# A change to a kernel

A Trainium2 kernel in raw Bass. Each change is traced through the code before it is run; then its result is given, and at the end why.

## The inputs

The reference program's inputs, by name, type and shape:

~~~text
L0_attn_x: float32 [8, 256, 128]
L0_attn_Wqa: float32 [128, 64]
L0_attn_Wqb: float32 [64, 128]
L0_attn_Wkva: float32 [128, 32]
L0_attn_Wkvb: float32 [32, 64]
L0_attn_Wout: float32 [128, 128]
L0_attn_bout: float32 [128]
L0_ffn_wqkv: float32 [2, 128, 1536]
L0_ffn_q_scale: float32 [2, 64]
L0_ffn_k_scale: float32 [2, 64]
L0_ffn_wo: float32 [2, 512, 128]
L0_ffn_ln_g: float32 [2, 128]
L0_ffn_ln_b: float32 [2, 128]
L0_ffn_w1: float32 [2, 128, 682]
L0_ffn_b1: float32 [2, 682]
L0_ffn_w2: float32 [2, 341, 128]
L0_ffn_b2: float32 [2, 128]
~~~

## The kernel

This version passes the check below. Parts that the changes do not touch are left out, as marked.

~~~python
import numpy as np
import concourse.bass as bass
from concourse import mybir
from contextlib import ExitStack
FP32 = mybir.dt.float32
BF16 = mybir.dt.bfloat16
ALU = mybir.AluOpType
ACT = mybir.ActivationFunctionType
AX = mybir.AxisListType
PARTS = 128
BATCH, SEQ, DIM = 8, 256, 128
TILES = SEQ // PARTS
A_HEADS, A_KV = 16, 4
A_D = DIM // A_HEADS
A_GROUP = A_HEADS // A_KV
A_QL, A_KVL = 64, 32
A_QK = A_HEADS + A_KV
A_SCALE = A_D ** -0.5
SPLIT = 3
A_STACK = SPLIT * SPLIT * A_D
A_COLS = PARTS // A_GROUP
DEPTH, HEADS, HD = 2, 8, 64
WINDOW = 64
INNER = HEADS * HD
PAIRS = HEADS // 2
QK_SCALE = 8.0
HID = int(DIM * 4 * 2 / 3)
HCH = [(c, min(PARTS, HID - c)) for c in range(0, HID, PARTS)]
NCH = len(HCH)
GROUPS = BATCH // 2
GT = 2 * TILES
EPS = 1e-5
TINY = 1e-24
NEG = -1e30
C_ID = 0
C_MA = C_ID + PARTS
# ... lines 37 to 39 left out
C_RA = C_MB1 + B1K
C_RB = C_RA + 2 * TILES * A_D
C_END = C_RB + 2 * TILES * 2 * HD
def shape_constants():
# ... lines 44 to 66 left out
    for n, (lo, hi) in enumerate(((cos, cos), (-sin, sin))):
        tab = np.concatenate([lo, hi], 1)
        both = np.stack([tab * np.tile(scale, 2), tab / np.tile(scale, 2)], 1).astype(f)
# ... lines 70 to 72 left out
ONE = 1
class Own:
    def __init__(self, eng, sem, per):
        self.eng, self.sem, self.per, self.n, self.base = eng, sem, per, 0, 0
    def begin(self, index):
        self.base, self.n = index * self.per, 0
    def end(self):
        assert self.n == self.per, (self.sem.name, self.n, self.per)
    def step(self, ins):
        self.n += 1
        ins.then_inc(self.sem, 1)
        self.eng.wait_ge(self.sem, self.base + self.n)
def build_program(nc, a, out):
    ctx = ExitStack()
    with ctx:
        def sb(name, shape, dt=FP32):
            return ctx.enter_context(nc.sbuf_tensor(name, shape, dt))
        def pb(name, shape, dt=FP32):
            return ctx.enter_context(nc.psum_tensor(name, shape, dt))
        def sem(name):
            return ctx.enter_context(nc.semaphore(name))
        const = sb("const", [PARTS, C_END])
        ident = const[:, C_ID:C_MA]
# ... lines 96 to 105 left out
        xT = sb("xT", [PARTS, BATCH, SEQ])
# ... lines 107 to 112 left out
        A_W = DIM + 2 * A_KV * A_D
# ... lines 114 to 141 left out
        z_a = sb("z_a", [PARTS, TILES, DIM])
# ... lines 143 to 189 left out
        bank = [pb(f"bank{i}", [PARTS, 1024]) for i in range(4)]
        ld_c, ld_x0, ld_x, ld_w = sem("ld_c"), sem("ld_x0"), sem("ld_x"), sem("ld_w")
        ld_att, ld_ffn, ld_m = sem("ld_att"), sem("ld_ffn"), sem("ld_m")
        st_out = sem("st_out")
        names = {}
        def S(name):
            if name not in names:
                names[name] = sem(name)
            return names[name]
        block = ctx.enter_context(nc.Block())
        def plain(eng):
            eng.sem_inc(S("plain"), 1)
        def full(i):
            return bank[i // 2][:, (i % 2) * 512:(i % 2) * 512 + 512]
        USES_Q = [(0, h, 4) for h in range(0, A_HEADS, 4)] + [(1, h, 2) for h in range(0, A_HEADS, 2)]
        NQ = len(USES_Q)
        USES_K = [u for h in range(0, A_HEADS, A_GROUP) for u in ((0, h, 2), (0, h + 2, 2), (1, h, 4))]
        NK = len(USES_K)
        STACKS = [(n, h0, min(8, A_QK - h0)) for n in range(TILES) for h0 in range(0, A_QK, 8)]
        NS = len(STACKS)
        M_LOADS = 16 * SPLIT
        USES_B = [(0, (0, 2, 4, 6)), (0, (1, 3, 5, 7)), (1, (0, 2)), (1, (1, 3)), (1, (4, 6)), (1, (5, 7))]
        NUB = len(USES_B)
        sc_b = [full(2), full(3), full(4)]
        pj = bank[0]
        pt_b = [full(5), full(6)]
        ov_b = full(7)
        def keys_b(qt):
            return PARTS if qt == 0 else B1K
        def p_slice_b(par, qt, h):
            return p_b0[par][:, h, :] if qt == 0 else p_b1[par][:, h, WINDOW:SEQ]
        def done(x, per, first):
            return per * x if first else per * (x - 1)
        lnf = [full(0), full(1)]
        up = [[full(2), full(3)], [full(4), full(5)]]
        down = full(6)
        @block.sync
        def _(e):
# ... lines 228 to 237 left out
            def load_layer(l, first=False):
# ... lines 239 to 252 left out
                for c, (h0, n) in enumerate(HCH):
                    e.dma_start(w2[0:n, c, :], w2l[:, h0:h0 + n, :].rearrange("o p n -> (o p) n")).then_inc(ld_ffn, 16)
                    for half in range(2):
                        col = half * HID + h0
# ... lines 257 to 270 left out
            with e.Fori(0, GROUPS) as g:
                e.wait_ge(S("last_done"), g + 1)
                e.dma_start(out[bass.ds(g * 2, 2), :, :].rearrange("b (t p) d -> p (b t) d", p=PARTS),
                            xl[:, bass.ds(g, 1), :, :].rearrange("p o t d -> p (o t) d")).then_inc(st_out, 16)
            e.wait_ge(st_out, 16 * GROUPS)
        FFN_LOADS = 1 + 3 * NCH + 3
        @block.tensor
        def _(t):
            for name in ("a_xnT a_qkv a_st a_sc a_mT a_p2 a_pv a_back a_oT a_y a_h0T b_qk b_vp b_trT b_sc b_pT b_pv b_y f_h f_ty f_up "
                         "f_down").split():
                t.sem_inc(S(name), ONE)
            t.wait_ge(ld_c, 16)
            t.wait_ge(ld_w, 16 * 6)
            t.transpose(full(0)[0:A_QL, 0:PARTS], wqa[:, :], ident)
            t.transpose(full(0)[0:A_KVL, PARTS:2 * PARTS], wkva[:, :], ident).then_inc(S("w_t"), 1)
            t.wait_ge(S("w_copied"), 2)
            t.matmul(full(1)[:, 0:DIM], wqaT[:, :], wqb[:, :], start=True, stop=True)
            t.matmul(full(1)[:, DIM:A_W], wkvaT[:, :], wkvb[:, :], start=True, stop=True).then_inc(S("w_prod"), 1)
            t.wait_ge(S("consts_cast"), 1)
            def a_norm_t(b):
                t.wait_ge(S("a_xn"), ONE + b + 1)
                t.wait_ge(S("a_st_out"), ONE + b * NS)
                for n in range(TILES):
                    m = t.transpose(full(7)[:, n * PARTS:(n + 1) * PARTS], xn[:, n, :], ident)
                m.then_inc(S("a_xnT"), 1)
            def a_proj(b):
                t.wait_ge(S("a_xnT_out"), ONE + b + 1)
                for n in range(TILES):
                    m = t.matmul(full(7)[:, n * A_W:(n + 1) * A_W], xnT[:, n * PARTS:(n + 1) * PARTS], w_a[:, :],
                                 start=True, stop=True)
                m.then_inc(S("a_qkv"), 1)
            def a_stack_t(b, k, first=False):
                n, h0, hs = STACKS[k]
                t.wait_ge(S("a_stack"), ONE + b * TILES + n + 1)
                if k > 1:
                    t.wait_ge(S("a_st_out"), ONE + b * NS + k - 1)
                elif k == 0 and not first:
                    t.wait_ge(S("a_h0T_out"), ONE + b - 2)
                dst = full(6 + k % 2).bitcast(BF16)
                for h in range(h0, h0 + hs):
                    m = t.transpose(dst[0:A_STACK, (h - h0) * PARTS:(h - h0 + 1) * PARTS],
                                    stack[:, n, h, :, :, :].rearrange("p i j d -> p (i j d)"), ident_h[:, :])
                m.then_inc(S("a_st"), 1)
            def a_scores_q(b, par, u):
                qt, h0, nh = USES_Q[u]
                nk = (qt + 1) * PARTS
                if u == 0:
                    t.wait_ge(S("a_st_out"), ONE + b * NS + NS)
                    t.wait_ge(S("a_mT_out"), ONE + b)
                if u >= 2:
                    t.wait_ge(S("a_mx"), ONE + b * NQ + u - 1)
                else:
                    t.wait_ge(S("a_mx"), ONE + b * NQ)
                dst = full(u % 2)
                for i in range(nh):
                    h = h0 + i
                    t.matmul(dst[:, i * nk:(i + 1) * nk], qkT_a[par][0:A_STACK, h, qt * PARTS:(qt + 1) * PARTS],
                             qkT_a[par][0:A_STACK, A_HEADS + h // A_GROUP, 0:nk], start=True, stop=False,
                             skip_group_check=True)
                t.matmul(dst.rearrange("p (h k) -> p h k", h=nh)[:, :, nk - PARTS:nk], ident_h[:, :],
                         mask_a[:, 0:nh, :], start=False, stop=True, skip_group_check=True).then_inc(S("a_sc"), 1)
            def a_turn_m(b):
                t.wait_ge(S("a_mp"), ONE + b + 1)
                plain(t)
                dst = full(0).bitcast(BF16)
                for n in range(TILES):
                    m = t.transpose(dst[0:SPLIT * A_HEADS, n * PARTS:(n + 1) * PARTS],
                                    m_part[:, n, :, :].rearrange("p i h -> p (i h)"), ident_h[:, :])
                m.then_inc(S("a_mT"), 1)
            def a_scores_k(b, par, u):
                kt, h0, nh = USES_K[u]
                q0 = kt * PARTS
                if u == 0:
                    t.wait_ge(ld_m, b * M_LOADS + M_LOADS)
                if u >= 2:
                    t.wait_ge(S("a_exp"), ONE + b * NK + u - 1)
                else:
                    t.wait_ge(S("a_exp"), ONE + b * NK)
                dst = full(2 + u % 2)
                t.matmul(dst, qkT_a[par][:, A_HEADS + h0 // A_GROUP, kt * PARTS:(kt + 1) * PARTS],
                         qkT_a[par][:, h0:h0 + nh, q0:SEQ], start=True, stop=False, skip_group_check=True)
                t.matmul(dst.rearrange("p (h q) -> p h q", h=nh)[:, :, 0:PARTS], mask_a[:, 0, :],
                         ident_4[:, 0:nh, :], start=False, stop=True, skip_group_check=True).then_inc(S("a_p2"), 1)
            def a_values(b, par, g):
                t.wait_ge(S("a_exp"), ONE + b * NK + 3 * g + 3)
                if g == 0:
                    t.wait_ge(S("a_v"), ONE + b + 1)
                    t.wait_ge(S("a_yin"), ONE + b)
                dst = full(4 + g // 2)[:, (g % 2) * SEQ:(g % 2 + 1) * SEQ]
                for kt in range(TILES):
                    for i in range(A_GROUP):
                        h = g * A_GROUP + i
                        src = pT_k0[:, h, :] if kt == 0 else pT_k1[:, h, :]
                        m = t.matmul(dst[i * A_COLS:(i + 1) * A_COLS, kt * PARTS:SEQ], v_a[par][:, kt, g, :], src,
                                     start=(kt == 0), stop=(kt == 1), tile_position=(0, i * A_COLS),
                                     skip_group_check=True)
                m.then_inc(S("a_pv"), 1)
            def a_turn_back(b):
                t.wait_ge(S("a_ov"), ONE + b * 2 + 2)
                for n in range(TILES):
                    for g in range(A_KV):
                        m = t.transpose(full(4 + n)[:, g * PARTS:(g + 1) * PARTS],
                                        ovT[:, g, n * PARTS:(n + 1) * PARTS], ident)
                m.then_inc(S("a_back"), 1)
            def a_turn_o(b):
                t.wait_ge(S("a_o"), ONE + b + 1)
                for n in range(TILES):
                    m = t.transpose(full(4)[:, n * PARTS:(n + 1) * PARTS], o_a[:, n, :], ident)
                m.then_inc(S("a_oT"), 1)
            def a_out(b):
                t.wait_ge(S("a_oT_out"), ONE + b + 1)
                for n in range(TILES):
                    m = t.matmul(full(4)[:, n * DIM:(n + 1) * DIM], oT_a[:, n * PARTS:(n + 1) * PARTS], wout[:, :],
                                 start=True, stop=True)
                m.then_inc(S("a_y"), 1)
            def a_h0(b):
                t.wait_ge(S("a_h0"), ONE + b + 1)
                for n in range(TILES):
                    m = t.transpose(full(6)[:, n * PARTS:(n + 1) * PARTS], z_a[:, n, :], ident)
                m.then_inc(S("a_h0T"), 1)
            def a_step(b, par, prev, one, two):
                nxt = 1 - par
                if two:
                    a_norm_t(b + 2)
                for u in range(NK):
                    a_scores_k(b, par, u)
                    if one:
                        a_scores_q(b + 1, nxt, u)
                    if two and u == 0:
                        a_proj(b + 2)
                    if u % 3 == 2 and u > 2:
                        a_values(b, par, u // 3 - 1)
                    if prev and u == 8:
                        a_h0(b - 1)
                if two:
                    a_stack_t(b + 2, 0)
                a_values(b, par, A_KV - 1)
                if two:
                    a_stack_t(b + 2, 1)
                a_turn_back(b)
                if one:
                    a_turn_m(b + 1)
                if two:
                    a_stack_t(b + 2, 2)
                a_turn_o(b)
                if two:
                    a_stack_t(b + 2, 3)
                a_out(b)
                if two:
                    a_stack_t(b + 2, 4)
                    a_stack_t(b + 2, 5)
            t.wait_ge(S("w_ready"), 2)
            a_norm_t(0)
            a_proj(0)
            for k in range(NS):
                a_stack_t(0, k, first=True)
            a_norm_t(1)
            a_proj(1)
            for u in range(NQ):
                a_scores_q(0, 0, u)
            a_turn_m(0)
            for k in range(NS):
                a_stack_t(1, k, first=True)
            a_step(0, 0, False, True, True)
            with t.Fori(0, (BATCH - 4) // 2) as j:
                a_step(2 * j + 1, 1, True, True, True)
                a_step(2 * j + 2, 0, True, True, True)
            a_step(BATCH - 3, 1, True, True, True)
            a_step(BATCH - 2, 0, True, True, False)
            a_step(BATCH - 1, 1, True, False, False)
            a_h0(BATCH - 1)
            def b_proj(i, n):
                if n == 0:
                    t.wait_ge(S("b_hT"), ONE + 2 * i + 2)
                    t.wait_ge(S("b_trT_out"), ONE + 4 * i)
                else:
                    t.wait_ge(S("b_rot"), ONE + 2 * i + 1)
                for c in range(2):
                    m = t.matmul(pj[:, c * INNER:(c + 1) * INNER], hT[:, n * PARTS:(n + 1) * PARTS],
                                 wqkv[:, c * INNER:(c + 1) * INNER], start=True, stop=True)
                m.then_inc(S("b_qk"), 1)
            def b_v(i):
                t.wait_ge(S("b_rot"), ONE + 2 * i + 2)
                for n in range(TILES):
                    m = t.matmul(pj[:, n * INNER:(n + 1) * INNER], hT[:, n * PARTS:(n + 1) * PARTS],
                                 wqkv[:, 2 * INNER:3 * INNER], start=True, stop=True)
                    m.then_inc(S("b_vp"), 1)
            def b_turn_qk(i, n):
                t.wait_ge(S("b_qkr"), ONE + 2 * i + n + 1)
                for c in range(2):
                    if n == 0:
                        t.wait_ge(S("b_v"), ONE + 2 * i + c + 1)
                    else:
                        t.wait_ge(S("b_trT_out"), ONE + 4 * i + c + 1)
                    for p in range(PAIRS):
                        m = t.transpose(pj[:, c * 512 + p * PARTS:c * 512 + (p + 1) * PARTS],
                                        rc[:, n, c, p * PARTS:(p + 1) * PARTS], ident)
                    m.then_inc(S("b_trT"), 1)
            def b_scores(x, par, u):
                qt, heads = USES_B[u]
                nk = keys_b(qt)
                if u == 0:
                    t.wait_ge(S("b_trT_out"), ONE + 4 * x + 4)
                t.wait_ge(S("b_exp"), ONE + x * NUB + (u - 2 if u >= 2 else 0))
                dst = sc_b[u % 3]
                mask = mask_b0[:, :, :] if qt == 0 else mask_b1[:, :, :]
# ... lines 477 to 486 left out
            def b_turn_p(i, par, h):
                t.wait_ge(S("b_p"), ONE + i * HEADS + h + 1)
                t.wait_ge(S("b_pT_act" if h % 2 == 0 else "b_pT_dve"), ONE + i * (HEADS // 2) + h // 2)
                dst = pt_b[h % 2]
                t.transpose(dst[:, 0:PARTS], p_b0[par][:, h, :], ident)
                for kb in range(2):
                    m = t.transpose(dst[:, (kb + 1) * PARTS:(kb + 2) * PARTS],
                                    p_b1[par][:, h, kb * PARTS:(kb + 1) * PARTS], ident)
                m.then_inc(S("b_pT"), 1)
# ... lines 496 to 511 left out
            def b_out(i):
                t.wait_ge(S("b_o"), ONE + 2 * i + 2)
                for p in range(PAIRS):
                    m = t.matmul(ov_b[:, 0:SEQ], wo[:, p, :], oT_b[:, p, :], start=(p == 0), stop=(p == PAIRS - 1))
                m.then_inc(S("b_y"), 1)
            def b_step(i, par, one, two):
                nxt = 1 - par
                if one:
# ... lines 520 to 552 left out
            def f_norm_t(i):
                t.wait_ge(S("f_hT"), ONE + 4 * i + 4)
                t.wait_ge(S("f_y"), ONE + i)
                for n in range(GT):
                    m = t.transpose(lnf[0][:, n * PARTS:(n + 1) * PARTS], hTf[:, n // TILES, (n % TILES) * PARTS:(n % TILES + 1) * PARTS], ident)
                m.then_inc(S("f_h"), 1)
            def f_back_t(i):
                t.wait_ge(S("f_y"), ONE + i + 1)
                t.wait_ge(S("f_yT"), ONE + i)
                for n in range(GT):
                    m = t.transpose(lnf[1][:, n * PARTS:(n + 1) * PARTS], yf[:, n, :], ident)
                m.then_inc(S("f_ty"), 1)
# ... lines 565 to 577 left out
            def f_down(i, c):
                h0, n = HCH[c]
                t.wait_ge(S("f_act"), ONE + i * NCH + c + 1)
                if c == 0:
                    t.wait_ge(S("f_x"), ONE + i)
                m = t.matmul(down[:, :], w2[0:n, c, :], act[0:n, c, :], start=(c == 0), stop=(c == NCH - 1))
                if c == NCH - 1:
                    m.then_inc(S("f_down"), 1)
            def f_body(i, more):
                f_up(i, 0)
                f_up(i, 1)
                if more:
                    f_norm_t(i + 1)
                f_up(i, 2)
                f_down(i, 0)
                f_down(i, 1)
                f_down(i, 2)
                if more:
                    f_back_t(i + 1)
            with t.Fori(0, DEPTH) as l:
                i0 = l * BATCH
                t.wait_ge(ld_att, l * 64 + 64)
                t.wait_ge(S("a_h0T_out"), ONE + BATCH)
                t.wait_ge(S("f_x"), ONE + l * GROUPS)
                b_proj(i0, 0)
# ... lines 603 to 630 left out
        def _(s):
# ... lines 632 to 634 left out
            s.wait_ge(S("w_t"), 1)
            s.activation(wqaT[:, :], full(0)[0:A_QL, 0:PARTS], ACT.Copy).then_inc(S("w_copied"), 1)
            s.activation(wkvaT[:, :], full(0)[0:A_KVL, PARTS:2 * PARTS], ACT.Copy).then_inc(S("w_copied"), 1)
            s.wait_ge(S("w_prod"), 1)
            s.activation(w_a[:, 0:DIM], full(1)[:, 0:DIM], ACT.Copy).then_inc(S("w_ready"), 1)
            s.activation(w_a[:, DIM:A_W].rearrange("p (c x) -> p c x", c=2),
                         full(1)[:, DIM:A_W].rearrange("p (x c) -> p c x", c=2), ACT.Copy).then_inc(S("w_ready"), 1)
            def a_xnT(b):
                s.wait_ge(S("a_xnT"), ONE + b + 1)
                s.wait_ge(S("a_qkv"), ONE + b)
                s.activation(xnT[:, :], full(7)[:, 0:SEQ], ACT.Copy).then_inc(S("a_xnT_out"), 1)
            def a_stack(b, n):
                s.wait_ge(S("a_parts"), ONE + b + 1)
                s.wait_ge(S("a_st"), ONE + b * NS)
                rows = A_HEADS * SPLIT
                s.activation(stack[:, n, 0:A_HEADS, :, :, :].rearrange("p h i j d -> p (h i) j d"),
                             parts[:, n, 0:A_HEADS, :, :].rearrange("p h i d -> p (h i) d").unsqueeze(2)
                             .broadcast_to([PARTS, rows, SPLIT, A_D]), ACT.Copy)
                s.activation(stack[:, n, A_HEADS:A_QK, :, :, :].rearrange("p h i j d -> p h i (j d)"),
                             parts[:, n, A_HEADS:A_QK, :, :].rearrange("p h j d -> p h (j d)").unsqueeze(2)
                             .broadcast_to([PARTS, A_KV, SPLIT, SPLIT * A_D]), ACT.Copy)\
                    .then_inc(S("a_stack"), 1)
            def a_stack_out(b, par, k, first=False):
                n, h0, hs = STACKS[k]
                s.wait_ge(S("a_st"), ONE + b * NS + k + 1)
                if k == 0 and not first:
                    s.wait_ge(S("a_p2"), ONE + (b - 1) * NK)
                src = full(6 + k % 2).bitcast(BF16)[0:A_STACK, 0:hs * PARTS].rearrange("p (h q) -> p h q", h=hs)
                s.activation(qkT_a[par][0:A_STACK, h0:h0 + hs, n * PARTS:(n + 1) * PARTS], src, ACT.Copy)\
                    .then_inc(S("a_st_out"), 1)
            def a_mT_out(b, first=False):
                s.wait_ge(S("a_mT"), ONE + b + 1)
                if not first:
                    s.wait_ge(ld_m, b * M_LOADS)
                s.activation(mT[:, :], full(0).bitcast(BF16)[0:SPLIT * A_HEADS, 0:SEQ], ACT.Copy)\
                    .then_inc(S("a_mT_out"), 1)
            def a_exp(b, u):
                kt, h0, nh = USES_K[u]
                s.wait_ge(S("a_p2"), ONE + b * NK + u + 1)
                if u == 0:
                    s.wait_ge(S("a_pv"), ONE + b * A_KV)
                dst = pT_k0[:, h0:h0 + nh, :] if kt == 0 else pT_k1[:, h0:h0 + nh, :]
                s.activation(dst.rearrange("p h q -> p (h q)"), full(2 + u % 2), ACT.Exp, scale=A_SCALE)\
                    .then_inc(S("a_exp"), 1)
            def a_ov(b, k):
                s.wait_ge(S("a_pv"), ONE + b * A_KV + 2 * k + 2)
                s.wait_ge(S("a_back"), ONE + b)
                s.activation(ovT[:, 2 * k:2 * k + 2, :].rearrange("p g q -> p (g q)"), full(4 + k), ACT.Copy)\
                    .then_inc(S("a_ov"), 1)
            def a_oT(b):
                s.wait_ge(S("a_oT"), ONE + b + 1)
                s.wait_ge(S("a_y"), ONE + b)
                s.activation(oT_a[:, :], full(4)[:, 0:SEQ], ACT.Copy).then_inc(S("a_oT_out"), 1)
            def a_h0T(b):
                s.wait_ge(S("a_h0T"), ONE + b + 1)
                s.activation(xT[:, bass.ds(b, 1), :].rearrange("p o s -> p (o s)"), full(6)[:, 0:SEQ], ACT.Copy)\
                    .then_inc(S("a_h0T_out"), 1)
            def a_step(b, par, prev, one, two):
                if two:
                    a_xnT(b + 2)
                for u in range(NK):
                    a_exp(b, u)
                    if prev and u == 8:
                        a_h0T(b - 1)
                    if two and u in (7, 8):
                        a_stack(b + 2, u - 7)
                    if u == 10:
                        a_ov(b, 0)
                if two:
                    a_stack_out(b + 2, par, 0)
                a_ov(b, 1)
                if two:
                    a_stack_out(b + 2, par, 1)
                if one:
                    a_mT_out(b + 1)
                if two:
                    a_stack_out(b + 2, par, 2)
                a_oT(b)
                if two:
                    for k in range(3, NS):
                        a_stack_out(b + 2, par, k)
            s.wait_ge(S("a_rows"), 1)
            a_xnT(0)
            for n in range(TILES):
                a_stack(0, n)
            for k in range(NS):
                a_stack_out(0, 0, k, first=True)
            a_xnT(1)
            for n in range(TILES):
                a_stack(1, n)
            a_mT_out(0, first=True)
            for k in range(NS):
                a_stack_out(1, 1, k, first=True)
            a_step(0, 0, False, True, True)
            with s.Fori(0, (BATCH - 4) // 2) as j:
# ... lines 730 to 733 left out
            a_step(BATCH - 1, 1, True, False, False)
            a_h0T(BATCH - 1)
            def b_hT(i, b):
                s.wait_ge(S("b_vp"), ONE + 2 * i)
                src = xT[:, bass.ds(b, 1), :].rearrange("p o s -> p (o s)")
                s.activation(hT[0:64, :], src[0:64, :], ACT.Copy).then_inc(S("b_hT"), 1)
                s.activation(hT[64:128, 1:SEQ], src[64:128, 0:SEQ - 1], ACT.Copy).then_inc(S("b_hT"), 1)
            def b_sq(i, n):
                s.wait_ge(S("b_qk"), ONE + 2 * i + n + 1)
                s.wait_ge(S("b_ss"), ONE + 2 * i + n)
                s.activation(sq[:, :, :].rearrange("p c n -> p (c n)"), pj[:, :], ACT.Square).then_inc(S("b_sq"), 1)
            def b_v(x, par, first=False):
                for n in range(TILES):
                    s.wait_ge(S("b_vp"), ONE + 2 * x + n + 1)
                    if n == 0:
                        s.wait_ge(S("b_pv"), ONE + done(x, PAIRS, first))
                    s.activation(v_b[par][:, n, :], pj[:, n * INNER:(n + 1) * INNER], ACT.Copy).then_inc(S("b_v"), 1)
            def b_qkT(x, par, n, first=False):
                for c in range(2):
                    s.wait_ge(S("b_trT"), ONE + 4 * x + 2 * n + c + 1)
                    if n == 0 and c == 0:
                        s.wait_ge(S("b_sc"), ONE + done(x, NUB, first))
                    s.activation(qkT[par][:, c, :, n * PARTS:(n + 1) * PARTS],
                                 pj[:, c * 512:(c + 1) * 512].rearrange("p (a q) -> p a q", a=PAIRS),
                                 ACT.Copy).then_inc(S("b_trT_out"), 1)
            def b_exp(x, par, u, first=False):
                qt, heads = USES_B[u]
                s.wait_ge(S("b_sc"), ONE + x * NUB + u + 1)
                s.wait_ge(S("b_nm"), ONE + x * NUB + u + 1)
                if u == 0:
                    s.wait_ge(S("b_pT"), ONE + done(x, HEADS, first))
                nk = keys_b(qt)
                for n, h in enumerate(heads):
                    m = s.activation(p_slice_b(par, qt, h), sc_b[u % 3][:, n * nk:(n + 1) * nk], ACT.Exp,
                                     bias=nm_b[par][:, qt, h:h + 1], scale=r_q8[par][:, qt, h:h + 1],
                                     accum_out=sum_b[par][:, qt, h:h + 1])
                m.then_inc(S("b_exp"), 1)
            def b_pT_out(i, h):
                s.wait_ge(S("b_pT"), ONE + i * HEADS + h + 1)
                if h >= 4:
                    s.wait_ge(S("b_pv"), ONE + i * PAIRS + h // 2 - 1)
                s.activation(pT_b[:, h % 4, :], pt_b[h % 2][:, 0:PARTS + SEQ], ACT.Copy).then_inc(S("b_pT_act"), 1)
            def b_o(i, k):
                s.wait_ge(S("b_pv"), ONE + i * PAIRS + 2 * k + 2)
                s.wait_ge(S("b_y"), ONE + i)
                s.activation(oT_b[:, 2 * k:2 * k + 2, :], ov_b[:, :].rearrange("p (a q) -> p a q", a=2), ACT.Copy)\
                    .then_inc(S("b_o"), 1)
            def b_step(i, b, par, one, two):
                nxt = 1 - par
                b_pT_out(i, 0)
# ... lines 784 to 808 left out
            def f_hT(i, g):
                s.wait_ge(S("f_h"), ONE + i)
                src = xT[:, bass.ds(g * 2, 2), :]
                for n in range(2):
                    s.activation(hTf[0:64, n, :], src[0:64, n, :], ACT.Copy).then_inc(S("f_hT"), 1)
                    s.activation(hTf[64:128, n, 1:SEQ], src[64:128, n, 0:SEQ - 1], ACT.Copy).then_inc(S("f_hT"), 1)
            def f_yT(i):
                s.wait_ge(S("f_ty"), ONE + i + 1)
                s.wait_ge(S("f_up"), ONE + i * (2 * NCH))
                s.activation(yfT[:, :], lnf[1], ACT.Identity, bias=ln_b[:, 0:1], scale=ln_g[:, 0:1])\
                    .then_inc(S("f_yT"), 1)
            def f_gate(i, c):
                h0, n = HCH[c]
                s.wait_ge(S("f_up"), ONE + i * (2 * NCH) + 2 * c + 1)
                s.wait_ge(S("f_act"), ONE + i * NCH)
                s.activation(gate[0:n, c, :], up[0][c % 2][0:n, :], ACT.Gelu, bias=b1[0:n, 1, c:c + 1])\
                    .then_inc(S("f_gate"), 1)
            def f_body(i, g, more):
                if more:
                    f_hT(i + 1, g + 1)
                for c in range(NCH):
                    f_gate(i, c)
                if more:
                    f_yT(i + 1)
            with s.Fori(0, DEPTH) as l:
                i0 = l * BATCH
                s.wait_ge(S("b_zero"), 2)
                s.wait_ge(S("f_x"), ONE + l * GROUPS)
                s.wait_ge(S("a_h0T_out"), ONE + BATCH)
                b_hT(i0, 0)
                b_sq(i0, 0)
# ... lines 840 to 862 left out
        def _(v):
# ... lines 864 to 887 left out
            def bcast_heads(x, n, h, d):
                return x.unsqueeze(2).broadcast_to([PARTS, n, h, d])
            def a_stats(k, b0, b1):
                v.wait_ge(ld_x if k else ld_x0, 16)
                for b in range(b0, b1):
                    for n in range(TILES):
# ... lines 894 to 902 left out
            def a_norm(b):
                one = bass.ds(b, 1)
                v.wait_ge(S("a_xnT"), ONE + b)
                for n in range(TILES):
                    m = v.tensor_scalar(xn[:, n, :], x_all[:, one, n, :].rearrange("p o d -> p (o d)"),
                                        mv[:, one, n, 0], rs1[:, one, n], ALU.subtract, ALU.mult)
                m.then_inc(S("a_xn"), 1)
            def a_rope(b):
                v.wait_ge(S("a_qkv"), ONE + b + 1)
                v.wait_ge(S("a_v"), ONE + b)
                qkv = full(7)[:, 0:TILES * A_W].rearrange("p (t w) -> p t w", t=TILES)
                w = A_QK * A_D
                qk = qkv[:, :, 0:w].rearrange("p t (h d) -> p t h d", d=A_D)
                v.tensor_tensor(rope_c[:, :, :, :], qk, bcast_heads(cos_a, TILES, A_QK, A_D), ALU.mult)
                for k in range(2):
                    v.tensor_tensor(rope_s[:, :, :, k::2], qk[:, :, :, 1 - k::2],
                                    bcast_heads(sin_a[:, :, k::2], TILES, A_QK, A_D // 2), ALU.mult)
                v.tensor_copy(v_new[:, :, :], qkv[:, :, w:A_W]).then_inc(S("a_rope"), 1)
            def a_split(b):
                own_x.begin(b)
                v.wait_ge(S("a_rope"), ONE + b + 1)
                v.wait_ge(S("a_stack"), ONE + b * TILES)
                own_x.step(v.tensor_tensor(rest[:, :, :, :], rope_c[:, :, :, :], rope_s[:, :, :, :], ALU.add))
                for i in range(SPLIT - 1):
                    own_x.step(v.tensor_copy(parts[:, :, :, i, :], rest[:, :, :, :]))
                    last = i == SPLIT - 2
                    m = v.tensor_tensor(parts[:, :, :, i + 1, :] if last else rest[:, :, :, :], rest[:, :, :, :],
                                        parts[:, :, :, i, :], ALU.subtract)
                    if last:
                        m.then_inc(S("a_parts"), 1)
                    else:
                        own_x.step(m)
                own_x.end()
            def a_max(b, u):
                qt, h0, nh = USES_Q[u]
                v.wait_ge(S("a_sc"), ONE + b * NQ + u + 1)
                if u == 0:
                    v.wait_ge(S("a_mp"), ONE + b)
                v.tensor_reduce(mx_a[:, qt, h0:h0 + nh], full(u % 2).rearrange("p (h k) -> p h k", h=nh),
                                AX.X, ALU.max).then_inc(S("a_mx"), 1)
            def a_split_m(b):
                own_m.begin(b)
                v.wait_ge(S("a_mx"), ONE + b * NQ + NQ)
                v.wait_ge(S("a_mT"), ONE + b)
                own_m.step(v.tensor_scalar(m_part[:, :, 0, :], mx_a[:, :, :], -1.0, None, ALU.mult))
                own_m.step(v.scalar_tensor_tensor(out=m_left[:, :, :], in0=mx_a[:, :, :], scalar=-1.0,
                                                  in1=m_part[:, :, 0, :], op0=ALU.mult, op1=ALU.subtract))
                own_m.step(v.tensor_copy(m_part[:, :, 1, :], m_left[:, :, :]))
                v.tensor_tensor(m_part[:, :, 2, :], m_left[:, :, :], m_part[:, :, 1, :], ALU.subtract)\
                    .then_inc(S("a_mp"), 1)
            def a_o(b):
                v.wait_ge(S("a_back"), ONE + b + 1)
                both = bank[2][:, :].rearrange("p (t h c) -> p t h c", t=TILES, c=A_COLS)
                v.reciprocal(inv_a[:, :, :], both[:, :, :, A_D]).then_inc(S("a_inv"), 1)
                v.wait_ge(S("a_inv"), ONE + b + 1)
                v.wait_ge(S("a_oT"), ONE + b)
                v.tensor_tensor(o_a[:, :, :].rearrange("p t (h d) -> p t h d", d=A_D), both[:, :, :, 0:A_D],
                                inv_a[:, :, :].unsqueeze(3).broadcast_to([PARTS, TILES, A_HEADS, A_D]), ALU.mult)\
                    .then_inc(S("a_o"), 1)
            def a_stats_of(b, k, src):
                for n in range(TILES):
                    m = v.bn_stats(st2[:, n, :], src[:, n, :])
                own_t.step(m)
                plain(v)
                for n in range(TILES):
                    m = v.bn_aggr(mv2[:, n, :], st2[:, n, :])
                own_t.step(m)
                v.tensor_scalar(ve2[:, :], mv2[:, :, 1], EPS, None, ALU.add).then_inc(S("a_ve2"), 1)
            def a_y(b):
                own_t.begin(b)
                v.wait_ge(S("a_y"), ONE + b + 1)
                v.tensor_tensor(y_a[:, :, :], full(4)[:, 0:TILES * DIM].rearrange("p (t d) -> p t d", t=TILES),
                                bout[:, :].unsqueeze(1).broadcast_to([PARTS, TILES, DIM]), ALU.add)\
                    .then_inc(S("a_yin"), 1)
                v.wait_ge(S("a_yin"), ONE + b + 1)
                a_stats_of(b, 0, y_a)
            def a_x1(b):
                v.wait_ge(S("a_rs2"), ONE + 2 * b + 1)
                v.wait_ge(S("a_h0T"), ONE + b)
                for n in range(TILES):
                    m = v.tensor_scalar(y_a[:, n, :], y_a[:, n, :], mv2[:, n, 0:1], rs2[:, n:n + 1],
                                        ALU.subtract, ALU.mult)
                own_t.step(m)
                x1 = x_all[:, bass.ds(b, 1), :, :].rearrange("p o t d -> p (o t) d")
                own_t.step(v.tensor_tensor(z_a[:, :, :], y_a[:, :, :], x1, ALU.add))
                a_stats_of(b, 1, z_a)
                own_t.step(v.tensor_tensor(x1, y_a[:, :, :], x1, ALU.add))
            def a_h0(b):
                v.wait_ge(S("a_rs2"), ONE + 2 * b + 2)
                for n in range(TILES):
                    m = v.tensor_scalar(z_a[:, n, :], z_a[:, n, :], mv2[:, n, 0:1], rs2[:, n:n + 1],
                                        ALU.subtract, ALU.mult)
                m.then_inc(S("a_h0"), 1)
                own_t.end()
            def a_step(b, prev, one, two):
                def maxima(u0, u1):
                    if one:
                        for u in range(u0, u1):
                            a_max(b + 1, u)
                if two:
                    a_norm(b + 2)
                if prev:
                    a_y(b - 1)
                maxima(0, 2)
                if two:
                    a_rope(b + 2)
                maxima(2, 3)
                if prev:
                    a_x1(b - 1)
                maxima(3, 5)
                if two:
                    a_split(b + 2)
                maxima(5, 7)
                if prev:
                    a_h0(b - 1)
                maxima(7, NQ)
                if one:
                    a_split_m(b + 1)
                a_o(b)
            v.wait_ge(S("half"), 1)
            a_stats(0, 0, 1)
            v.wait_ge(S("a_rs"), 1)
            a_norm(0)
            a_rope(0)
            a_split(0)
            a_stats(1, 1, BATCH)
            v.wait_ge(S("a_rs"), 2)
            a_norm(1)
            a_rope(1)
            a_split(1)
            for u in range(NQ):
                a_max(0, u)
            a_split_m(0)
# ... lines 1036 to 1041 left out
            a_x1(BATCH - 1)
            a_h0(BATCH - 1)
            def l_tables(l):
                v.wait_ge(ld_att, l * 64 + 64)
                v.wait_ge(S("b_rot"), ONE + l * (BATCH * TILES))
                for n in range(TILES):
                    v.tensor_tensor(tab_c[:, n, :, :], rot_raw[:, 0, n, :, :], scales[:, :, :], ALU.mult)
                    for k in range(2):
                        o = slice(k * (HD // 2), (k + 1) * (HD // 2))
                        p = slice((1 - k) * (HD // 2), (2 - k) * (HD // 2))
                        m = v.tensor_tensor(tab_s[:, n, :, o], rot_raw[:, 1, n, :, o], scales[:, :, p], ALU.mult)
                m.then_inc(S("b_tab"), 1)
                v.wait_ge(S("b_tab"), ONE + l + 1)
            def b_norms(i, n):
                v.wait_ge(S("b_sq"), ONE + 2 * i + n + 1)
                v.wait_ge(S("b_r"), ONE + 2 * i)
                v.tensor_reduce(ss[:, n, :], sq[:, :, :].rearrange("p c (h d) -> p (c h) d", d=HD), AX.X, ALU.add)\
                    .then_inc(S("b_ss"), 1)
                v.wait_ge(S("b_ss"), ONE + 2 * i + n + 1)
                v.tensor_scalar(ss[:, n, :], ss[:, n, :], TINY, None, ALU.max).then_inc(S("b_n2"), 1)
# ... lines 1062 to 1075 left out
            def b_r8(x, par, first=False):
                v.wait_ge(S("b_r"), ONE + 2 * x + 2)
                v.wait_ge(S("b_exp"), ONE + done(x, NUB, first))
                v.tensor_scalar(r_q8[par][:, :, :], r_qk[:, :, 0:HEADS], QK_SCALE, None, ALU.mult)\
                    .then_inc(S("b_r8"), 1)
            def b_max(x, par, u):
                qt, heads = USES_B[u]
                nk = keys_b(qt)
                v.wait_ge(S("b_sc"), ONE + x * NUB + u + 1)
                hs = slice(heads[0], heads[-1] + 1, 2)
                v.tensor_reduce(mx_b[par][:, qt, hs],
                                sc_b[u % 3][:, 0:len(heads) * nk].rearrange("p (h k) -> p h k", k=nk),
                                AX.X, ALU.max).then_inc(S("b_mx"), 1)
                v.wait_ge(S("b_mx"), ONE + x * NUB + u + 1)
                v.scalar_tensor_tensor(out=nm_b[par][:, qt, hs], in0=mx_b[par][:, qt, hs], scalar=-1.0,
                                       in1=r_q8[par][:, qt, hs], op0=ALU.mult, op1=ALU.mult).then_inc(S("b_nm"), 1)
            def b_probs(i, par, k):
                v.wait_ge(S("b_exp"), ONE + i * NUB + (4 if k == 0 else 6))
                h0 = 4 * k
                v.reciprocal(inv_b[par][:, :, h0:h0 + 4], sum_b[par][:, :, h0:h0 + 4]).then_inc(S("b_inv"), 1)
                v.wait_ge(S("b_inv"), ONE + 2 * i + k + 1)
                for h in range(h0, h0 + 4):
                    for qt in range(2):
                        m = v.tensor_scalar(p_slice_b(par, qt, h), p_slice_b(par, qt, h),
                                            inv_b[par][:, qt, h:h + 1], None, ALU.mult)
                    m.then_inc(S("b_p"), 1)
            def b_pT_out(i, h):
                v.wait_ge(S("b_pT"), ONE + i * HEADS + h + 1)
                if h >= 4:
                    v.wait_ge(S("b_pv"), ONE + i * PAIRS + h // 2 - 1)
                v.tensor_copy(pT_b[:, h % 4, :], pt_b[h % 2][:, 0:PARTS + SEQ]).then_inc(S("b_pT_dve"), 1)
            def b_x(i, b):
                v.wait_ge(S("b_y"), ONE + i + 1)
                x = xT[:, bass.ds(b, 1), :].rearrange("p o s -> p (o s)")
                v.tensor_tensor(x, ov_b[:, 0:SEQ], x, ALU.add).then_inc(S("b_x"), 1)
            def b_step(i, b, par, one, two):
                nxt = 1 - par
                b_probs(i, par, 0)
# ... lines 1114 to 1140 left out
            def f_stats(i):
                v.wait_ge(S("f_h"), ONE + i + 1)
                for n in range(GT):
                    m = v.bn_stats(stf[:, n, :], lnf[0][:, n * PARTS:(n + 1) * PARTS])
                m.then_inc(S("f_st"), 1)
                v.wait_ge(S("f_st"), ONE + i + 1)
                plain(v)
                for n in range(GT):
                    m = v.bn_aggr(mvf[:, n, :], stf[:, n, :])
                m.then_inc(S("f_mv"), 1)
                v.wait_ge(S("f_mv"), ONE + i + 1)
                v.tensor_scalar(vef[:, :], mvf[:, :, 1], EPS, None, ALU.add).then_inc(S("f_ve"), 1)
            def f_norm(i):
                v.wait_ge(S("f_rs"), ONE + i + 1)
                v.wait_ge(S("f_ty"), ONE + i)
                for n in range(GT):
                    m = v.tensor_scalar(yf[:, n, :], lnf[0][:, n * PARTS:(n + 1) * PARTS], mvf[:, n, 0:1],
                                        rsf[:, n:n + 1], ALU.subtract, ALU.mult)
                m.then_inc(S("f_y"), 1)
            def f_act(i, c):
                h0, n = HCH[c]
                v.wait_ge(S("f_up"), ONE + i * (2 * NCH) + 2 * c + 2)
                v.wait_ge(S("f_gate"), ONE + i * NCH + c + 1)
                v.wait_ge(S("f_down"), ONE + i)
                v.scalar_tensor_tensor(out=act[0:n, c, :], in0=up[1][c % 2][0:n, :], scalar=b1[0:n, 0, c:c + 1],
                                       in1=gate[0:n, c, :], op0=ALU.add, op1=ALU.mult).then_inc(S("f_act"), 1)
            def f_x(i, g):
                v.wait_ge(S("f_down"), ONE + i + 1)
                x = xT[:, bass.ds(g * 2, 2), :].rearrange("p o s -> p (o s)")
                v.scalar_tensor_tensor(out=x, in0=down[:, :], scalar=b2[:, 0:1], in1=x, op0=ALU.add, op1=ALU.add)\
                    .then_inc(S("f_x"), 1)
            def f_body(i, g, more):
                f_act(i, 0)
                f_act(i, 1)
                if more:
                    f_stats(i + 1)
                f_act(i, 2)
                if more:
                    f_norm(i + 1)
                f_x(i, g)
# ... lines 1181 to 1228 left out
        def _(g):
# ... lines 1230 to 1232 left out
            def a_rs(k, b0, b1):
                g.wait_ge(S("a_ve"), k + 1)
                w = (b1 - b0) * TILES
                g.tensor_tensor(rs1[:, b0:b1, :].rearrange("p b t -> p (b t)"),
                                ve[:, b0:b1, :].rearrange("p b t -> p (b t)"), minus_half[:, 0:w], ALU.pow)\
                    .then_inc(S("a_rs"), 1)
            def a_v(b, par, first=False):
                g.wait_ge(S("a_rope"), ONE + b + 1)
                if not first:
                    g.wait_ge(S("a_pv"), ONE + (b - 1) * A_KV)
                plain(g)
                g.tensor_copy(v_a[par][:, :, :, 0:A_D], v_new[:, :, :].rearrange("p t (h d) -> p t h d", d=A_D))\
                    .then_inc(S("a_v"), 1)
            def a_rs2(b):
                for k in range(2):
                    g.wait_ge(S("a_ve2"), ONE + 2 * b + k + 1)
                    g.tensor_tensor(rs2[:, :], ve2[:, :], minus_half[:, 0:TILES], ALU.pow).then_inc(S("a_rs2"), 1)
            def a_step(b, par, prev, one):
                if one:
                    a_v(b + 1, 1 - par)
                if prev:
                    a_rs2(b - 1)
# ... lines 1255 to 1264 left out
            def b_norm(i, n):
                g.wait_ge(S("b_n2"), ONE + 2 * i + n + 1)
                g.wait_ge(S("b_r8"), ONE + i)
                g.tensor_tensor(r_qk[:, n, :], ss[:, n, :], minus_half[:, :], ALU.pow).then_inc(S("b_r"), 1)
                g.wait_ge(S("b_rot"), ONE + 2 * i + n + 1)
                g.tensor_tensor(rc[:, n, :, :], rc[:, n, :, :], rs[:, n, :, :], ALU.add).then_inc(S("b_add"), 1)
                g.wait_ge(S("b_add"), ONE + 2 * i + n + 1)
                k = rc[:, n, 1, :].rearrange("p (h d) -> p h d", d=HD)
                g.tensor_tensor(k, k, r_qk[:, n, HEADS:2 * HEADS].unsqueeze(2).broadcast_to([PARTS, HEADS, HD]),
                                ALU.mult).then_inc(S("b_qkr"), 1)
# ... lines 1275 to 1284 left out
_INS = ["L0_attn_x", "L0_attn_Wqa", "L0_attn_Wqb", "L0_attn_Wkva", "L0_attn_Wkvb", "L0_attn_Wout", "L0_attn_bout",
        "L0_ffn_wqkv", "L0_ffn_q_scale", "L0_ffn_k_scale", "L0_ffn_wo", "L0_ffn_ln_g", "L0_ffn_ln_b", "L0_ffn_w1",
        "L0_ffn_b1", "L0_ffn_w2", "L0_ffn_b2"]
def kernel(**inputs):
# ... lines 1289 to 1294 left out
    for name in _INS:
        x = _np.ascontiguousarray(inputs[name])
        arrays[f"in_{name}_dram"] = x
        args[name] = nc.dram_tensor(f"in_{name}_dram", x.shape, _mybir.dt.from_np(x.dtype), kind="ExternalInput").ap()
    arrays["consts_dram"] = shape_constants()
    args["consts"] = nc.dram_tensor("consts_dram", arrays["consts_dram"].shape, _mybir.dt.float32,
                                    kind="ExternalInput").ap()
    out = nc.dram_tensor("out_dram", (BATCH, SEQ, DIM), _mybir.dt.float32, kind="ExternalOutput").ap()
# ... lines 1303 to 1306 left out
~~~

## The check

Each version is built for the chip and then run in the instruction-level simulator with its race detector on. The run must end, and the outputs must be finite and agree with the reference within bounds. A version can fail by a data race, a semaphore race, a deadlock, NaN or inf, wrong values, a read of memory that it has not written, or a refusal by the build. The simulator fills memory that was never written with NaN and refuses most reads of bytes that still belong to an earlier tile. The race detector takes semaphore waits and drains, with what follows from them, as order. Queue order serves between TensorE's matmuls and transposes, except in the row-tile case below; on another engine it does not order a compute instruction's write after an earlier compute instruction's read, whatever the distance. It also counts as data races, when nothing orders them, two engines on one PSUM bank and 32-partition quadrant, reads included; two matmuls from different row tiles of one tiling mode into one bank and quadrant; and two Pool instructions in which different Q7 cores both read or both write the same 16 partitions, the cores being counted from each operand's start partition. A wait on an engine's compute instruction covers its earlier compute instructions. Most reads of SBUF or PSUM bytes last written under another tensor's name are refused, padding included.

## Change 1, to the kernel above

~~~diff
--- before.py
+++ after.py
@@ -205,7 +205,7 @@
         NQ = len(USES_Q)
         USES_K = [u for h in range(0, A_HEADS, A_GROUP) for u in ((0, h, 2), (0, h + 2, 2), (1, h, 4))]
         NK = len(USES_K)
-        STACKS = [(n, h0, min(8, A_QK - h0)) for n in range(TILES) for h0 in range(0, A_QK, 8)]
+        STACKS = [(n, h0, min(8, A_QK - h0)) for h0 in range(0, A_QK, 8) for n in range(TILES)]
         NS = len(STACKS)
         M_LOADS = 16 * SPLIT
         USES_B = [(0, (0, 2, 4, 6)), (0, (1, 3, 5, 7)), (1, (0, 2)), (1, (1, 3)), (1, (4, 6)), (1, (5, 7))]
@@ -299,24 +299,26 @@
                     m = t.matmul(full(7)[:, n * A_W:(n + 1) * A_W], xnT[:, n * PARTS:(n + 1) * PARTS], w_a[:, :],
                                  start=True, stop=True)
                 m.then_inc(S("a_qkv"), 1)
-            def a_stack_t(b, k, first=False):
+            def a_stack_t(b, k):
                 n, h0, hs = STACKS[k]
                 t.wait_ge(S("a_stack"), ONE + b * TILES + n + 1)
                 if k > 1:
                     t.wait_ge(S("a_st_out"), ONE + b * NS + k - 1)
-                elif k == 0 and not first:
-                    t.wait_ge(S("a_h0T_out"), ONE + b - 2)
+                elif k == 0:
+                    t.wait_ge(S("a_st_out"), ONE + b * NS)
                 dst = full(6 + k % 2).bitcast(BF16)
                 for h in range(h0, h0 + hs):
                     m = t.transpose(dst[0:A_STACK, (h - h0) * PARTS:(h - h0 + 1) * PARTS],
                                     stack[:, n, h, :, :, :].rearrange("p i j d -> p (i j d)"), ident_h[:, :])
                 m.then_inc(S("a_st"), 1)
-            def a_scores_q(b, par, u):
+            def a_scores_q(b, par, u, prev=False):
                 qt, h0, nh = USES_Q[u]
                 nk = (qt + 1) * PARTS
                 if u == 0:
                     t.wait_ge(S("a_st_out"), ONE + b * NS + NS)
                     t.wait_ge(S("a_mT_out"), ONE + b)
+                    if prev:
+                        t.wait_ge(S("a_h0T_out"), ONE + b - 2)
                 if u >= 2:
                     t.wait_ge(S("a_mx"), ONE + b * NQ + u - 1)
                 else:
@@ -386,7 +388,7 @@
             def a_h0(b):
                 t.wait_ge(S("a_h0"), ONE + b + 1)
                 for n in range(TILES):
-                    m = t.transpose(full(6)[:, n * PARTS:(n + 1) * PARTS], z_a[:, n, :], ident)
+                    m = t.transpose(full(0)[:, SEQ + n * PARTS:SEQ + (n + 1) * PARTS], z_a[:, n, :], ident)
                 m.then_inc(S("a_h0T"), 1)
             def a_step(b, par, prev, one, two):
                 nxt = 1 - par
@@ -395,42 +397,41 @@
                 for u in range(NK):
                     a_scores_k(b, par, u)
                     if one:
-                        a_scores_q(b + 1, nxt, u)
+                        a_scores_q(b + 1, nxt, u, prev)
                     if two and u == 0:
                         a_proj(b + 2)
                     if u % 3 == 2 and u > 2:
                         a_values(b, par, u // 3 - 1)
-                    if prev and u == 8:
-                        a_h0(b - 1)
-                if two:
-                    a_stack_t(b + 2, 0)
+                    if two and u in (9, 10):
+                        a_stack_t(b + 2, u - 9)
+                if two:
+                    a_stack_t(b + 2, 2)
                 a_values(b, par, A_KV - 1)
                 if two:
-                    a_stack_t(b + 2, 1)
+                    a_stack_t(b + 2, 3)
+                if one:
+                    a_turn_m(b + 1)
+                if prev:
+                    a_h0(b - 1)
+                if two:
+                    a_stack_t(b + 2, 4)
                 a_turn_back(b)
-                if one:
-                    a_turn_m(b + 1)
-                if two:
-                    a_stack_t(b + 2, 2)
+                if two:
+                    a_stack_t(b + 2, 5)
                 a_turn_o(b)
-                if two:
-                    a_stack_t(b + 2, 3)
                 a_out(b)
-                if two:
-                    a_stack_t(b + 2, 4)
-                    a_stack_t(b + 2, 5)
             t.wait_ge(S("w_ready"), 2)
             a_norm_t(0)
             a_proj(0)
             for k in range(NS):
-                a_stack_t(0, k, first=True)
+                a_stack_t(0, k)
             a_norm_t(1)
             a_proj(1)
             for u in range(NQ):
                 a_scores_q(0, 0, u)
             a_turn_m(0)
             for k in range(NS):
-                a_stack_t(1, k, first=True)
+                a_stack_t(1, k)
             a_step(0, 0, False, True, True)
             with t.Fori(0, (BATCH - 4) // 2) as j:
                 a_step(2 * j + 1, 1, True, True, True)
@@ -657,8 +658,8 @@
             def a_stack_out(b, par, k, first=False):
                 n, h0, hs = STACKS[k]
                 s.wait_ge(S("a_st"), ONE + b * NS + k + 1)
-                if k == 0 and not first:
-                    s.wait_ge(S("a_p2"), ONE + (b - 1) * NK)
+                if not first:
+                    s.wait_ge(S("a_p2"), ONE + (b - 2) * NK + (NK // 2 if h0 == 0 else NK))
                 src = full(6 + k % 2).bitcast(BF16)[0:A_STACK, 0:hs * PARTS].rearrange("p (h q) -> p h q", h=hs)
                 s.activation(qkT_a[par][0:A_STACK, h0:h0 + hs, n * PARTS:(n + 1) * PARTS], src, ACT.Copy)\
                     .then_inc(S("a_st_out"), 1)
@@ -687,32 +688,32 @@
                 s.activation(oT_a[:, :], full(4)[:, 0:SEQ], ACT.Copy).then_inc(S("a_oT_out"), 1)
             def a_h0T(b):
                 s.wait_ge(S("a_h0T"), ONE + b + 1)
-                s.activation(xT[:, bass.ds(b, 1), :].rearrange("p o s -> p (o s)"), full(6)[:, 0:SEQ], ACT.Copy)\
+                s.activation(xT[:, bass.ds(b, 1), :].rearrange("p o s -> p (o s)"), full(0)[:, SEQ:2 * SEQ], ACT.Copy)\
                     .then_inc(S("a_h0T_out"), 1)
             def a_step(b, par, prev, one, two):
                 if two:
                     a_xnT(b + 2)
                 for u in range(NK):
                     a_exp(b, u)
-                    if prev and u == 8:
-                        a_h0T(b - 1)
-                    if two and u in (7, 8):
-                        a_stack(b + 2, u - 7)
+                    if two and u in (4, 5):
+                        a_stack(b + 2, u - 4)
+                    if two and u in (9, 10):
+                        a_stack_out(b + 2, par, u - 9)
                     if u == 10:
                         a_ov(b, 0)
                 if two:
-                    a_stack_out(b + 2, par, 0)
+                    a_stack_out(b + 2, par, 2)
                 a_ov(b, 1)
                 if two:
-                    a_stack_out(b + 2, par, 1)
+                    a_stack_out(b + 2, par, 3)
                 if one:
                     a_mT_out(b + 1)
-                if two:
-                    a_stack_out(b + 2, par, 2)
+                if prev:
+                    a_h0T(b - 1)
+                if two:
+                    a_stack_out(b + 2, par, 4)
+                    a_stack_out(b + 2, par, 5)
                 a_oT(b)
-                if two:
-                    for k in range(3, NS):
-                        a_stack_out(b + 2, par, k)
             s.wait_ge(S("a_rows"), 1)
             a_xnT(0)
             for n in range(TILES):
@@ -1003,19 +1004,19 @@
                     a_norm(b + 2)
                 if prev:
                     a_y(b - 1)
-                maxima(0, 2)
+                maxima(0, 1)
                 if two:
                     a_rope(b + 2)
-                maxima(2, 3)
+                maxima(1, 2)
+                if two:
+                    a_split(b + 2)
+                maxima(2, 4)
                 if prev:
                     a_x1(b - 1)
-                maxima(3, 5)
-                if two:
-                    a_split(b + 2)
-                maxima(5, 7)
+                maxima(4, 8)
                 if prev:
                     a_h0(b - 1)
-                maxima(7, NQ)
+                maxima(8, NQ)
                 if one:
                     a_split_m(b + 1)
                 a_o(b)
~~~

### Trace

1. The diff in order.
- `STACKS`: now iterates h0 outside n: k0=(0,0,8), k1=(1,0,8), k2=(0,8,8), k3=(1,8,8), k4=(0,16,4), k5=(1,16,4). Banks full(6) and full(7) still follow k%2.
- `a_stack_t`: k==0 waits `a_st_out` instead of `a_h0T_out`.
- `a_scores_q`: new `prev` argument, and at u==0 a wait on `a_h0T_out` of ONE+b-2.
- PE `a_h0`: destination moves from full(6)[0:256] to full(0)[256:512].
- PE `a_step`: stack transposes 0 and 1 at u=9 and 10; 2 to 5 spread out; `a_turn_m(b+1)` then `a_h0(b-1)` near the end. Prologue drops `first`.
- ACT `a_stack_out`: waits on `a_p2` at a half or full count of step b-2 for every k.
- ACT `a_h0T`: source is full(0)[256:512].
- ACT `a_step`: stack at u=4 and 5, stack_out at 9 and 10, `a_h0T` after `a_mT_out`.
- DVE `a_step`: the maxima, rope, split, x1 and h0 are interleaved differently.

2. STACKS coverage. Six entries, NS=6. Heads 0 to 19 are covered for both tiles, and hs is at most 8, so dst is 1024 bf16 columns, which is one bank. `a_stack` counts by tile: k=1 waits ONE+2b+2, so both tiles must be written. That closes by count.

3. Are full(6) and full(7) free when `a_stack_t(b+2, 0)` and `(b+2, 1)` write them? k=0 waits `a_st_out` ≥ 1+6(b+2), so every earlier stack_out is finished, including k=5 on full(7). full(7) was also read by `a_rope(b+2)`. `a_parts` follows rope on DVE, `a_stack` waits for `a_parts`, and PE waits for `a_stack`. Later k wait for stack_out k-2: k=2 needs one done, k=5 needs four. For full(6), h0 no longer uses it. Both banks are covered.

4. Does the early stack_out overwrite qkT_a[par] while `a_scores_k(b)` still reads it? USES_K has 12 entries. Uses 0 to 5 read query heads 0 to 7; uses 6 to 11 read heads 8 to 15 and key heads 18 and 19. Stack_out of b+2 with h0=0 waits `a_p2` ≥ 1+12b+6; with h0 of 8 or 16 it waits 1+12b+12. Key heads 16 to 19 lie in h0=16. The earlier `a_scores_q(b)` reads on PE precede these matmuls. No overlap.

5. Could the new order deadlock? One middle step, b=1:
- PE at u=9 runs scores_k(9) needing exps 0 to 7 and scores_q(9) needing maxima 0 to 7. DVE does max 7 before `a_h0(0)`. PE then does stack_t(3,0), which needs `a_stack` from ACT after exp 4, hence `a_parts`, which DVE produces after max 1.
- ACT after exp 9 waits for stack_t(3,0). PE scores_k(10) needs exps 0 to 8, which are done. exp 10 and stack_out(1) follow, then `a_ov(1,0)`, whose `a_pv` count of 2 came at u=8.
- stack_t(2) needs stack_out(0). values(3) needs exp 11, which ACT issues before stack_out(2). `a_ov(1,1)` then proceeds, and stack_out(3) follows stack_t(3).
- turn_m(2) waits `a_mp`, which needs maxima 0 to 11; these need scores_q. stack_t(4) needs three outs, stack_t(5) four, and both are issued by ACT before or without `a_h0T`.
- DVE `a_x1(0)` waits `a_h0T` ≥ 1+0. At b=2 it needs h0(0), issued by PE in step 1.
Every wait has a source issued ahead of it, so no cycle shows. Rope(b+2) after max 0 needs `a_proj`, which PE issues at u=0 behind scores_q(0); that also holds.

6. Does scores_q in the next step wait for ACT's read of full(0)[256:512]? Step b calls `a_scores_q(b+1, ..., prev)`, so the wait is `a_h0T_out` ≥ ONE+b-1. Step 2 asks for 2, i.e. `a_h0T(0)`, whose transpose was in step 1. Step 1 asks for 1, already met, and no h0 has run. Sound.

7. What is in bank 0 when `a_h0(b-1)` writes it? The PE lines are now `if one: a_turn_m(b+1)` and, right after, `if prev: a_h0(b-1)`. At b=1:
- `a_turn_m(2)` writes `full(0).bitcast(BF16)` [0:48, 0:256], which is bytes 0 to 511 of bank 0, on partitions 0 to 47, and increments `a_mT` to 1+3.
- ACT then may run `a_mT_out(2)`: `s.wait_ge(S("a_mT"), ONE + b + 1)`, then a Copy reading `full(0).bitcast(BF16)[0:48, 0:SEQ]`, quadrants 0 and 1.
- PE next runs `a_h0(0)`: its only wait is `t.wait_ge(S("a_h0"), ONE + b + 1)`, a value of 2. It writes full(0)[:, 256:512], all four quadrants of bank 0, bytes 1024 to 2047.
The bytes are disjoint but the bank and quadrants 0 and 1 are shared. The Trainium skill's PSUM page says a TensorE write against a ScalarE read in one bank and quadrant collides whatever the columns.

8. Does any wait order the two? The `a_h0` increment comes from DVE `a_h0(0)`, placed between max 7 and max 8, before `a_split_m(2)`. DVE gives `a_mp` afterwards, and turn_m waits for it, so the `a_h0` wait is already satisfied at turn_m. Nothing in it descends from `a_mT_out(2)`, which needs the later turn_m. The wait on `a_mT_out` in scores_q belongs to the next step. PE is not made to wait for `a_mT_out` between the two, so the pair is open, in every step b=1 to 6. Before the change `a_h0` wrote full(6) at u=8, and turn_m was followed by nothing on bank 0.

9. Step 7 (one False): `a_h0(6)` on full(0). `a_mT_out(7)` and `a_h0T(5)` precede ACT's exps of step 7, and PE has waited on those `a_exp` values, so this step is ordered. The closing `a_h0(7)` waits for DVE's h0(7), which descends from `a_out(7)`, `a_oT_out(7)` and so from `a_h0T(6)`.

10. DVE against bank 0 in `a_h0`: with one True, turn_m waited for `a_mp`, after all twelve maxima, so DVE reads of full(0) are over. Splitting earlier waits `a_stack` ≥ ONE+2(b+2), all earlier copies, so parts is safe.

11. Weighing. Stack order, half-count waits, deadlock and next-step reuse of bank 0 all close. What remains is `a_h0(b-1)` writing bank 0 directly behind `a_turn_m(b+1)` while ACT copies mT out of that bank, first at b=1, with no wait between them. The detector counts this as a bank race. The values would probably be unaffected in simulation because the bytes differ, so the race report is the expected first failure.

Verdict before the run: it fails with a data race (chance of passing: 4 in 100).

### Result

The version failed with a data race.

~~~text
PsumBankConflict: PSUM bank conflict (core 0): Activation READ(bank0) and the earlier PE WRITE(bank0) both use PSUM bank 0, partitions 0-31, and nothing orders them: the earlier instruction is PE instruction #436 and engine Activation is only synchronized with PE instructions through #434.
Prior Instruction I-849 :  PE Matmult out=[dt.float32@bank0_set+384:[[1024, 128], [1, 128]]] in=[dt.float32@const_set:[[1120, 128], [1, 128]], dt.float32@z_a_set+128:[[256, 128], [1, 128]]] start_tensor_calc=True stop_tensor_calc=True is_transpose=True tile_size=(128, 128) tile_position=(0, 0)  update:S[a_h0T]++1
Current Instruction I-2828 : ACT Activation wait:S[ld_m]>=R[Activation_tmp_2825] out=[dt.bfloat16@mT_set:[[256, 48], [1, 256]]] in=[dt.bfloat16@bank0_set:[[2048, 48], [1, 256]], 0, 1, 0] func=ActivationFunctionType.Copy  update:S[a_mT_out]++1
~~~

## Trying a fix

Steps 7 and 8 found this fault. PE #436 is the second transpose of `a_h0(0)`, into bank 0 at column 384. I-2828 is `a_mT_out(2)`, synchronized only through #434, the last transpose of `a_turn_m(2)`. PE needs a wait on that copy's `a_mT_out`.

~~~diff
--- before.py
+++ after.py
@@ -412,4 +412,6 @@
                 if one:
                     a_turn_m(b + 1)
+                    if prev:
+                        t.wait_ge(S("a_mT_out"), ONE + b + 2)
                 if prev:
                     a_h0(b - 1)
~~~

`a_mT_out(b + 1)` raises its semaphore to ONE + b + 2, so `a_h0(b - 1)` then follows the copy. ACT reaches that copy through `a_stack_out` 2 and 3 and `a_ov(b, 1)`, whose PE producers all precede the new wait, so no cycle appears. Step 7 has `one` False and skips a count that never comes. The remaining risk is a second race in the reordered steps or in left-out lines. Chance of passing: 88 in 100.

The patched version passed the check.

The pass confirms that ordering `a_h0(b - 1)` after the copy closes the race and adds no deadlock in the simulator; the patched version was not run on a chip. The patch cures the fault. It gives up the overlap of ACT's mT copy with the `a_h0` transposes, and PE work behind them, such as `a_stack_t(b + 2, 4)`, now waits too. The batch numbers in `a_h0(0)`, `a_turn_m(2)` and `a_mT_out(2)` are likely, since the message prints no b, and that #434 is the last transpose of `a_turn_m` is read from the code order.

## Why change 1 failed

The deciding rule, in the check and on the Trainium skill's PSUM page, goes by bank and 32-partition quadrant, not by column. Before the change `a_h0` wrote `full(6)`, and the next bank 0 write after `a_turn_m` was `a_scores_q`, behind its `a_mT_out` wait; after the last `a_turn_m` it was `b_proj`, behind the wait on `a_h0T_out`. A chip is exposed too: that page measures the pairing as `PSUM_COLLISION`, with mostly wrong data for the reader when they overlap.

The trace in hindsight. The forecast before the run was right. Step 7 found the pair and step 8 decided it, by showing that the `a_h0` wait is already satisfied at `a_turn_m` and that PE does not wait for `a_mT_out` between the two blocks. The recounts of those steps hold: `a_mT` reaches 4 for b = 1, `a_h0` needs 2, the bytes are 0 to 511 against 1024 to 2047, and the pair is open for b = 1 to 6. The trace named no second fault. The patched version keeps the new stack order, the half-count `a_p2` waits, the place of `a_h0` in bank 0 and the DVE interleaving, so its pass supports steps 2 to 6, step 9, and step 10 for the simulator.

To carry over. When a PSUM scratch area is moved into unused columns of another bank, list every other engine's reads and writes of that bank, in the quadrants of the new write, and find the wait that orders each one; disjoint columns give no protection within a shared quadrant.
